# A change to a kernel

A Trainium2 kernel in raw Bass. Each change is traced through the code before it is run; then its result is given, and at the end why.

## The inputs

The reference program's inputs, by name, type and shape:

~~~text
x: float32 [16, 64, 128, 128]
L0_conv_weight: float32 [64, 64, 3, 3]
L1_conv_dictionary: float32 [1024, 512]
~~~

## The kernel

This version passes the check below. Parts that the changes do not touch are left out, as marked.

~~~python
import numpy as np
import concourse.bass as bass
from concourse import mybir
from contextlib import ExitStack
F32 = mybir.dt.float32
F16 = mybir.dt.float16
BF16 = mybir.dt.bfloat16
U32 = mybir.dt.uint32
ALU = mybir.AluOpType
ACT = mybir.ActivationFunctionType
AX = mybir.AxisListType
P = 128
CIN = 64
W = 128
PAIRS = 64
# ... lines 16 to 19 left out
ATOMS = 512
NA = ATOMS // P
KMAX = 5
T = 4
GROUPS = 2
TILES = T * GROUPS
# ... lines 26 to 31 stand in the diff
SLOTS = GROUPS * KMAX * T
GN_EPS = 1e-5
# ... lines 34 to 66 stand in the diff
    ctx = ExitStack()
    with ctx:
        def sb(name, shape, dt=F32):
            return ctx.enter_context(nc.sbuf_tensor(name, shape, dt))
        def sem(name):
            return ctx.enter_context(nc.semaphore(name))
        xa = [sb(f"xa{n}", [P, PAIRS + 2, W]) for n in range(2)]
        xn = sb("xn", [P, XN_RING, CP + 1, W + 2])
        z = sb("z", [P, 2, 2, PATCH, P])
        dn = sb("dn", [P, ND, ATOMS])
# ... lines 77 to 80 left out
        hot = sb("hot", [P, T, ATOMS], BF16)
        mask = sb("mask", [P, T, ATOMS], F16)
        ce = sb("ce", [P, KMAX, ATOMS])
        ct = sb("ct", [P, NA, T * P])
        junk = sb("junk", [P, 4, ATOMS], BF16)
        count = sb("count", [P, ATOMS], F16)
        ident = sb("ident", [P, P])
        avg = sb("avg", [P, P])
        top8 = sb("top8", [P, T, 8])
        idx8 = sb("idx8", [P, T, 8], U32)
        which = sb("which", [P, GROUPS, KMAX, T])
        hsel = sb("hsel", [P, GROUPS, KMAX, T])
        v = sb("v", [P, GROUPS, KMAX, KMAX, T])
        rd = sb("rd", [P, GROUPS, KMAX, T])
        nl = sb("nl", [P, GROUPS, KMAX, KMAX, T])
        na = sb("na", [P, GROUPS, KMAX, T])
        sq = sb("sq", [P, KMAX, T])
# ... lines 98 to 106 stand in the diff
        gen_ps = [ctx.enter_context(nc.psum_tensor(f"gen_ps{n}", [P, ATOMS], F32)) for n in range(2)]
        ct_ps = ctx.enter_context(nc.psum_tensor("ct_ps", [P, NA, P], F32))
        score = [ctx.enter_context(nc.psum_tensor(f"score{n}", [P, ATOMS], F32)) for n in range(2)]
        st_ps = ctx.enter_context(nc.psum_tensor("st_ps", [P, ATOMS], F32))
        setup(nc, ctx, sem, w_taps, atoms, ident_in, avg_in, gram, dn, dt_, wc, h, u, count, ident, avg,
              rd, gen_ps, ct_ps, st_ps)
        x_loaded = [sem(f"x_loaded{q}") for q in range(QUARTERS)]
        x_edge = [sem(f"x_edge{n}") for n in range(2)]
        vector_passed = sem("vector_passed")
# ... lines 116 to 122 stand in the diff
        xn_ready = sem("xn_ready")
        conv_done = sem("conv_done")
        x1_ready = sem("x1_ready")
        x1_stats = sem("x1_stats")
# ... lines 127 to 129 left out
        h_updated = sem("h_updated")
        h_masked = sem("h_masked")
        score_ready = sem("score_ready")
        top_found = sem("top_found")
# ... lines 134 to 142 stand in the diff
        ce_turned = sem("ce_turned")
        ct_ready = sem("ct_ready")
        recon_done = sem("recon_done")
# ... lines 146 to 163 stand in the diff
            if loop:
                return True, True, True
            return i < images, 1 <= i <= images, i >= 2
        block = ctx.enter_context(nc.Block())
        @block.sync
        def _(sp):
            for q in range(QUARTERS):
                loaded(sp, q, 0, 0)
            sp.wait_ge(x_edge[0], 16)
            for q in range(QUARTERS // 2):
                sp.wait_ge(x_loaded[q], 16)
                loaded(sp, q, 1, 1)
            def stop_until(sem_, value):
                sp.wait_ge(sem_, value)
                sp.sem_inc(sync_passed, 1)
            def period(i, par, loop=False):
                own, b, p = parts(i, loop)
# ... lines 181 to 187 stand in the diff
                        if p:
                            stop_until(out_stored[q], at(i, 16, -16))
                        elif i == 1:
                            stop_until(x_loaded[q], 16)
                            if q == QUARTERS - 1:
                                stop_until(x_edge[1], 16)
                        if not (isinstance(i, int) and i == 0):
                            loaded(sp, q, i, par)
# ... lines 196 to 202 stand in the diff
                            stop_until(out_stored[q], at(i, 16, 0))
                            loaded(sp, q, i + 1, 1 - par)
# ... lines 205 to 251 stand in the diff
                    act.wait_ge(gn_step, at(img, 2 * GN_STEPS, 2 * GN_STEPS))
                    if not (isinstance(img, int) and img == 0 and t < 2):
                        act.wait_ge(corr_done, at(img, TILES, t - 1))
                    for ph in range(2):
                        rows = xa[q][:, 1 + t * TP + ph:1 + (t + 1) * TP:2, :]
                        last = act.activation(z[:, t % 2, ph].rearrange("p j (h w) -> p h w j", h=TP // 2),
                                              rows.rearrange("p h (w j) -> p h w j", j=PATCH), ACT.Identity,
                                              scale=fac[q][:, 1, 0:1], bias=fac[q][:, 1, 1:2])
                    last.then_inc(z_ready, 1)
                elif kind == "h":
                    t, = a
                    img = i - 1 if t >= T else i
                    act.wait_ge(corr_done, at(img, TILES, t + 1))
                    if not (isinstance(img, int) and img == 0):
                        act.wait_ge(picked, at(img, GROUPS * PICKS, (t // T + 1) * PICKS - GROUPS * PICKS))
                    act.activation(h[:, t, :], gen_ps[t % 2][:], ACT.Copy).then_inc(h_ready, 1)
                elif kind == "xn":
                    c, = a
                    if c == 0:
                        act.wait_ge(gn_step, at(i, 2 * GN_STEPS, GN_STEPS))
                        for n in range(2):
                            act.wait_ge(x_edge[n], at(i, 16, 16))
                    if not (isinstance(i, int) and i == 0 and c < XN_RING):
                        act.wait_ge(conv_done, at(i, CHUNKS, c - XN_RING + 1))
                    for tau in range(2):
                        src = 1 - tau
                        ps_, pd = slice(64 * src, 64 * src + 64), slice(64 * tau, 64 * tau + 64)
                        rows = slice(c * CP + tau, c * CP + tau + CP + 1)
                        sc, bi = fac[par][ps_, 0, 0:1], fac[par][ps_, 0, 1:2]
                        act.activation(xn[pd, c % XN_RING, :, 1:W + 1], xa[par][ps_, rows, :], ACT.Identity,
                                       scale=sc, bias=bi)
                        for to, of in ((0, W - 1), (W + 1, 0)):
# ... lines 284 to 295 stand in the diff
                    if b:
                        if k > 0:
                            act.wait_ge(h_masked, at(img, LATER, (g * (KMAX - 1) + k - 1) * T + t + 1))
                        else:
                            act.wait_ge(h_ready, at(img, TILES, g * T + t + 1))
                        if not (isinstance(img, int) and img == 0 and s < 2):
# ... lines 302 to 354 stand in the diff
                        .rearrange("p h (w j) -> p j h w", j=PATCH)[:, pj]
# ... lines 356 to 378 stand in the diff
                else:
                    stop_until(gn_root, at(i, 2, n + 1))
                    dve.reciprocal(gsc[:, 5:6], gsc[:, 4:5]).then_inc(gn_step, 1)
                    after(6)
                    dve.tensor_tensor(gsc[:, 6:7], gsc[:, 3:4], gsc[:, 5:6], ALU.mult).then_inc(gn_step, 1)
                    after(7)
                    dve.tensor_scalar(gsc[:, 7:8], gsc[:, 6:7], gsc[:, 4:5], 0.5, ALU.add, ALU.mult)\
                        .then_inc(gn_step, 1)
                    after(8)
                    dve.reciprocal(fac[par][:, n, 0:1], gsc[:, 7:8]).then_inc(gn_step, 1)
                    after(9)
                    dve.tensor_scalar(fac[par][:, n, 1:2], gsc[:, 0:1], -1.0, fac[par][:, n, 0:1], ALU.mult, ALU.mult)\
                        .then_inc(gn_step, 1)
            def pursuit_step(img, g, k, between):
                base = (g * KMAX + k) * T
                later = (g * (KMAX - 1) + k - 1) * T
                picks = g * PICKS + T * sum(1 + j for j in range(k))
                def search(t):
                    n = base + t
                    stop_until(score_ready, at(img, SLOTS, n + 1))
                    dve.max(top8[:, t, :], score[n % 2][:]).then_inc(top_found, 1)
                def locate(t):
                    n = base + t
                    if k:
                        dve.wait_ge(row_loaded[t], at(img, 16 * GROUPS * (KMAX - 1), 16 * (g * (KMAX - 1) + k)))
                    stop_until(top_found, at(img, SLOTS, n + 1))
# ... lines 405 to 419 stand in the diff
                            out=junk[:, n % 4, :], in0=h[:, g * T + t, :] if j < 0 else u[:, t, j, :],
                            in1=hot[:, t, :], scale=1.0, scalar=0.0, op0=ALU.mult, op1=ALU.add,
# ... lines 422 to 430 stand in the diff
                        one_hot(t - 1)
                    locate(t)
                    if t > 0:
                        between(base + t - 1)
                        pick(t - 1)
                one_hot(T - 1)
# ... lines 437 to 483 stand in the diff
                done = g * ALG + (1 if k == 0 else 6 * k)
                dve.wait_ge(alg_step, at(img, GROUPS * ALG, done))
                for j in range(k):
                    for t in range(T):
                        if j == 0:
                            dve.wait_ge(row_loaded[t], at(img, 16 * GROUPS * (KMAX - 1), 16 * (g * (KMAX - 1) + k + 1)))
                        else:
                            dve.wait_ge(row_step, at(img, GROUPS * ROWS, rows + (j - 1) * T + t + 1))
                        dve.scalar_tensor_tensor(u[:, t, k, :], u[:, t, j, :], nl[:, g, k, j, t:t + 1], u[:, t, k, :],
                                                 ALU.mult, ALU.add).then_inc(row_step, 1)
                for t in range(T):
                    if k == 0:
                        dve.wait_ge(row_loaded[t], at(img, 16 * GROUPS * (KMAX - 1), 16 * (g * (KMAX - 1) + 1)))
                    else:
                        dve.wait_ge(row_step, at(img, GROUPS * ROWS, rows + (k - 1) * T + t + 1))
                    hh = h[:, g * T + t, :]
# ... lines 500 to 510 stand in the diff
                            for t in range(T):
# ... lines 512 to 525 stand in the diff
            def turn(img, g):
                for t in range(T):
                    n = g * T + t
                    for j in range(KMAX):
                        pe.wait_ge(ce_ready, at(img, TILES * KMAX, n * KMAX + j + 1))
                        if j == 0 and not (isinstance(img, int) and img == 0 and n == 0):
                            pe.wait_ge(ct_ready, at(img, TILES, n))
                        for a in range(NA):
                            last = pe.matmul(ct_ps[:, a, :], ce[:, j, a * P:(a + 1) * P], ident[:], is_transpose=True,
                                             start=(j == 0 and a == 0), stop=(j == KMAX - 1), skip_group_check=True)
                        last.then_inc(ce_turned, 1)
            def recon(img, g):
                for d in range(ND):
                    if d == 0:
                        pe.wait_ge(ct_ready, at(img, TILES, (g + 1) * T))
                    if d < 2:
                        after = img + 1 if g else img
                        pe.wait_ge(h_ready, at(after, TILES, (T if g else TILES) - 1 + d)
                                   if not (isinstance(after, int) and after >= images) else at(images - 1, TILES, TILES))
                    else:
                        pe.wait_ge(recon_added, at(img, GROUPS * ND, g * ND + d - 1))
# ... lines 547 to 549 left out
            def correlate(img, half):
                for t in range(half * T, half * T + T):
                    pe.wait_ge(z_ready, at(img, TILES, t + 1))
                    if t % T >= 2:
                        pe.wait_ge(h_ready, at(img, TILES, t - 1))
                    elif not (isinstance(img, int) and img == 0):
                        pe.wait_ge(recon_added, at(img, GROUPS * ND, (1 + half) * ND - GROUPS * ND - 1 + t % T))
                    elif half:
                        pe.wait_ge(h_ready, t - 1)
                    for d in range(ND):
                        last = pe.matmul(gen_ps[t % 2][:], z[:, t % 2, d // PATCH, d % PATCH, :], dn[:, d, :],
                                         start=(d == 0), stop=(d == ND - 1))
# ... lines 562 to 568 stand in the diff
                for c in range(CHUNKS):
                    pe.wait_ge(xn_ready, at(i, CHUNKS, c + 1))
                    if not (isinstance(i, int) and i == 0 and c < 2):
                        pe.wait_ge(x1_ready, at(i, CHUNKS, c - 1))
                    for m in range(2 * TAPS):
                        rows, tap = divmod(m, TAPS)
                        last = pe.matmul(conv_ps[c % 2][:], wc[:, m, :], xn[:, c % XN_RING, rows:rows + CP, tap:tap + W],
                                         start=(m == 0), stop=(m == 2 * TAPS - 1))
                    last.then_inc(conv_done, 1)
# ... lines 578 to 583 stand in the diff
                if own:
                    average(i, 0)
                    convolve(i)
                if b:
                    turn(i - 1, 0)
                if own:
                    average(i, 1)
                if b:
# ... lines 592 to 599 stand in the diff
    atoms_in = sem("atoms_in")
# ... lines 601 to 615 left out
    with nc.Block() as block:
        @block.sync
        def _(sp):
            sp.dma_start(dn[:], atoms).then_inc(atoms_in, 16)
            sp.dma_start(ident[:], ident_in).then_inc(consts_in, 16)
            sp.dma_start(avg[:], avg_in).then_inc(consts_in, 16)
            sp.wait_ge(cleared, 1)
# ... lines 623 to 629 left out
            sp.wait_ge(taps_in, 16 * 6)
            for a in range(NA):
                sp.wait_ge(gram_copied, 2 * a + 2)
                sp.dma_start(gram[a * P:(a + 1) * P, :], u[:, a, 0, :]).then_inc(gram_out, 16)
            sp.wait_ge(gram_out, 16 * NA)
        @block.gpsimd
        def _(pool):
# ... lines 637 to 640 left out
        def _(act):
            act.wait_ge(atoms_in, 16)
            for d in range(ND):
                act.activation(u[:, d // 2, d % 2, :], dn[:, d, :], ACT.Square).then_inc(squared, 1)
            act.wait_ge(summed, 1)
            act.activation(h[:, 0, :], st_ps[:], ACT.Sqrt).then_inc(rooted, 1)
            for n in range(2 * NA):
                act.wait_ge(turned, n + 1)
                a, half = divmod(n, 2)
                act.activation(dt_[:, a, half * 4:half * 4 + 4, :], ct_ps[:], ACT.Copy).then_inc(turned_copied, 1)
        @block.vector
        def _(dve):
# ... lines 653 to 658 left out
            dve.reciprocal(h[:, 2, :], h[:, 1, :]).then_inc(inverse, 1)
# ... lines 660 to 678 left out
        def _(pe):
# ... lines 680 to 721 left out
~~~

## The check

Each version is built for the chip and then run in the instruction-level simulator with its race detector on. The run must end, and the outputs must be finite and agree with the reference within bounds. A version can fail by a data race, a semaphore race, a deadlock, NaN or inf, wrong values, a read of memory that it has not written, or a refusal by the build. The simulator fills memory that was never written with NaN and refuses most reads of bytes that still belong to an earlier tile. The race detector takes semaphore waits and drains, with what follows from them, as order. Queue order serves between TensorE's matmuls and transposes, except in the row-tile case below; on another engine it does not order a compute instruction's write after an earlier compute instruction's read, whatever the distance. It also counts as data races, when nothing orders them, two engines on one PSUM bank and 32-partition quadrant, reads included; two matmuls from different row tiles of one tiling mode into one bank and quadrant; and two Pool instructions in which different Q7 cores both read or both write the same 16 partitions, the cores being counted from each operand's start partition. A wait on an engine's compute instruction covers its earlier compute instructions. Most reads of SBUF or PSUM bytes last written under another tensor's name are refused, padding included.

## Change 1, to the kernel above

~~~diff
--- before.py
+++ after.py
@@ -26,6 +26,8 @@
 TP = PAIRS // TILES
 CP = 4
 CHUNKS = PAIRS // CP
+SWEEP = 8
+SUMS = 2 * (PAIRS // SWEEP) + 2
 QUARTERS = 4
 QP = PAIRS // QUARTERS
 XN_RING = 4
@@ -34,33 +36,56 @@
 NORM_EPS = 1e-10
 DIAG_EPS = 1e-5
 GN_STEPS = 10
-PICKS = T * sum(1 + k for k in range(KMAX))
+PICKS = T * (sum(1 + k for k in range(KMAX - 1)) + 1)
 ROWS = T * sum(range(KMAX - 1))
-ALG = 1 + 6 * (KMAX - 1) - 1 + 1 + 2 * (KMAX - 1)
+ALG = 1 + 6 * (KMAX - 2) - 1
+SOLVE = 6 + 1 + 2 * (KMAX - 1)
 VECTOR_PLAN = {
-    1: [("ra", 1, 0), ("xs", 0)], 2: [("xs", 1), ("ra", 1, 1)], 3: [("ra", 1, 2), ("ra", 1, 3)],
-    4: [("ra", 1, 4), ("ra", 1, 5)], 5: [("ra", 1, 6)], 6: [("ra", 1, 7)],
-    9: [("xs", 2)], 10: [("xs", 3), ("gn", 0, 0)], 11: [("gn", 0, 1), ("gn", 0, 2)],
-    13: [("ca", 0), ("ca", 1)], 14: [("ca", 2), ("ca", 3)], 15: [("ca", 4)], 16: [("ca", 5), ("ca", 6)],
-    17: [("ca", 7), ("ca", 8)], 18: [("ca", 9)], 19: [("ca", 10)], 21: [("ca", 11)],
-    22: [("ca", 12)], 23: [("ca", 13)], 24: [("ca", 14)],
-    25: [("ca", 15), ("ce", 0, 0), ("zs",), ("gn", 1, 0)], 26: [("ce", 0, 1), ("ce", 0, 2)],
+    0: [("co", 1), ("ce", 1, 0), ("ce", 1, 1)], 1: [("ce", 1, 2)],
+    2: [("ce", 1, 3), ("ra", 1, 0), ("ra", 1, 1)], 3: [("ra", 1, 2)], 4: [("ra", 1, 3), ("ra", 1, 4)],
+    5: [("ra", 1, 5), ("ra", 1, 6)], 6: [("ra", 1, 7)], 11: [("gn", 0, 1), ("gn", 0, 2)],
+    13: [("ca", 0), ("ca", 1)], 14: [("ca", 2), ("ca", 3), ("zs", 0), ("zs", 1)], 15: [("ca", 4), ("zs", 2)],
+    16: [("ca", 5), ("ca", 6), ("zs", 3), ("zs", 4)], 17: [("ca", 7), ("ca", 8), ("zs", 5), ("zs", 6)],
+    18: [("ca", 9), ("zs", 7), ("zs", 8)], 19: [("ca", 10), ("zs", 9)], 21: [("ca", 11), ("zs", 10), ("co", 0)],
+    22: [("ca", 12), ("zs", 11)], 23: [("ca", 13), ("zs", 12)], 24: [("ca", 14), ("zs", 13)],
+    25: [("ca", 15), ("zs", 14), ("ce", 0, 0), ("zs", 15), ("gn", 1, 0)], 26: [("ce", 0, 1), ("ce", 0, 2)],
     27: [("ce", 0, 3), ("gn", 1, 1)], 28: [("gn", 1, 2)], 29: [("ra", 0, 0)], 30: [("ra", 0, 1), ("ra", 0, 2)],
     31: [("ra", 0, 3)], 32: [("ra", 0, 4), ("ra", 0, 5)], 33: [("ra", 0, 6)], 34: [("ra", 0, 7)],
 }
+POOL_PLAN = {
+    0: [("vp", 1, 3)], 16: [("vp", 0, 0)], 17: [("vp", 0, 1)], 18: [("vp", 0, 2)], 19: [("vp", 0, 3)],
+    37: [("vp", 1, 0)], 38: [("vp", 1, 1)], 39: [("vp", 1, 2)],
+}
 SCALAR_PLAN = {
-    0: [("ct", 1, 2)], 1: [("ct", 1, 3)],
-    3: [("z", 4)], 4: [("z", 5)], 7: [("h", 4), ("z", 6)], 8: [("h", 5), ("z", 7)], 9: [("h", 6)], 10: [("h", 7)],
-    11: [("rt", 0)], 12: [("xn", 0), ("xn", 1), ("xn", 2)], 13: [("xn", 3), ("xn", 4)], 14: [("xn", 5), ("xn", 6)],
-    15: [("xn", 7)], 16: [("xn", 8), ("xn", 9)], 17: [("xn", 10)], 18: [("xn", 11), ("xn", 12)],
-    20: [("xn", 13)], 22: [("xn", 14)], 23: [("xn", 15)],
-    26: [("ct", 0, 0)], 27: [("ct", 0, 1), ("ct", 0, 2)], 28: [("ct", 0, 3), ("rt", 1)],
-    30: [("z", 0)], 31: [("z", 1)], 35: [("h", 0), ("z", 2)], 36: [("h", 1), ("z", 3)],
-    37: [("h", 2)], 38: [("h", 3)],
+    0: [("vs", 1, 2), ("vs", 1, 3)], 1: [("sm", 0), ("ct", 1, 0)], 2: [("ct", 1, 1), ("ct", 1, 2)],
+    3: [("ct", 1, 3), ("z", 4)], 4: [("z", 5), ("sm", 1)], 5: [("sm", 2)], 6: [("sm", 3), ("me",), ("sv", 0)],
+    7: [("h", 4), ("z", 6), ("sv", 1)], 8: [("h", 5), ("z", 7), ("sv", 2)], 9: [("h", 6), ("sv", 3), ("va",)],
+    10: [("h", 7)], 11: [("rt", 0)], 12: [("xn", 0), ("xn", 1), ("xn", 2)], 13: [("xn", 3), ("xn", 4)],
+    14: [("xn", 5), ("xn", 6)], 15: [("xn", 7)], 16: [("xn", 8), ("xn", 9)], 17: [("vs", 0, 0), ("xn", 10)],
+    18: [("vs", 0, 1), ("xn", 11), ("xn", 12)], 19: [("vs", 0, 2)], 20: [("xn", 13), ("vs", 0, 3)],
+    22: [("xn", 14)], 23: [("xn", 15)], 26: [("ct", 0, 0)], 27: [("ct", 0, 1), ("ct", 0, 2)],
+    28: [("ct", 0, 3), ("rt", 1)], 30: [("z", 0)], 31: [("z", 1)], 35: [("h", 0), ("z", 2)],
+    36: [("h", 1), ("z", 3)], 37: [("h", 2)], 38: [("h", 3), ("vs", 1, 0)], 39: [("vs", 1, 1)],
 }
-OWN = ("xs", "ca", "zs", "gn", "xn", "rt")
+OWN = ("sm", "me", "sv", "va", "ca", "zs", "gn", "xn", "rt")
+def lag(what, s):
+    kind, n = what[0], what[-1]
+    if kind in OWN or (kind in "zh" and n < T):
+        return 0
+    return 2 if kind not in "zh" and what[1] == 1 and s < SLOTS // 2 else 1
+class Image:
+    def __init__(self, turn, n):
+        self.turn, self.n = turn, n
+    def __sub__(self, less):
+        return Image(self.turn, self.n - less)
+    def __add__(self, more):
+        return Image(self.turn, self.n + more)
+def number(image):
+    return image if isinstance(image, int) else image.turn * 2 + image.n
 def at(image, per_image, n):
-    return image * per_image + n
+    if isinstance(image, int):
+        return image * per_image + n
+    return image.turn * (2 * per_image) + (image.n * per_image + n)
 def preact_conv_pursuit(nc, x, w_taps, atoms, ident_in, avg_in, out):
     images = x.shape[0]
     gram = nc.dram_tensor("gram_rows", (ATOMS, ATOMS), F32).ap()
@@ -98,9 +123,15 @@
         ss = sb("ss", [P, T])
         dd = sb("dd", [P, T])
         xc = sb("xc", [P, GROUPS, KMAX, T])
+        sq_last = sb("sq_last", [P, KMAX - 1, T])
+        ss_last = sb("ss_last", [P, T])
+        dd_last = sb("dd_last", [P, T])
         tmp = sb("tmp", [P, KMAX, T])
-        bn = [sb(f"bn{n}", [P, CHUNKS, 6]) for n in range(2)]
-        mv = sb("mv", [P, 2])
+        bn = sb("bn", [P, CHUNKS, 6])
+        mv = sb("mv", [P, 2, 2])
+        minus_mean = sb("minus_mean", [P, 1])
+        sums = sb("sums", [P, 2, PAIRS // SWEEP])
+        junk_sums = sb("junk_sums", [P, SWEEP, W], BF16)
         gsc = sb("gsc", [P, 8])
         fac = [sb(f"fac{n}", [P, 2, 2]) for n in range(2)]
         conv_ps = [ctx.enter_context(nc.psum_tensor(f"conv_ps{n}", [P, CP, W], F32)) for n in range(2)]
@@ -116,7 +147,7 @@
         pool_passed = sem("pool_passed")
         sync_passed = sem("sync_passed")
         out_stored = [sem(f"out_stored{q}") for q in range(QUARTERS)]
-        x_stats = sem("x_stats")
+        x_sums = sem("x_sums")
         gn_step = sem("gn_step")
         gn_sum = sem("gn_sum")
         gn_root = sem("gn_root")
@@ -134,9 +165,13 @@
         atom_found = sem("atom_found")
         which_ready = sem("which_ready")
         hot_ready = sem("hot_ready")
+        mask_started = sem("mask_started")
         mask_ready = sem("mask_ready")
         picked = sem("picked")
         alg_step = sem("alg_step")
+        v_product = sem("v_product")
+        v_summed = sem("v_summed")
+        solve_step = sem("solve_step")
         row_step = sem("row_step")
         row_loaded = [sem(f"row_loaded{t}") for t in range(T)]
         ce_ready = sem("ce_ready")
@@ -146,18 +181,18 @@
         recon_added = sem("recon_added")
         LATER = SLOTS - GROUPS * T
         def loaded(eng, q, image, par):
-            eng.dma_start(xa[par][:, 1 + q * QP:1 + (q + 1) * QP, :], x[image][:, q * QP:(q + 1) * QP, :])\
+            eng.dma_start(xa[par][:, 1 + q * QP:1 + (q + 1) * QP, :], x[number(image)][:, q * QP:(q + 1) * QP, :])\
                 .then_inc(x_loaded[q], 16)
             if q == 0:
-                eng.dma_start(xa[par][:, PAIRS + 1, :], x[image][:, 0, :]).then_inc(x_edge[0], 16)
+                eng.dma_start(xa[par][:, PAIRS + 1, :], x[number(image)][:, 0, :]).then_inc(x_edge[0], 16)
             if q == QUARTERS - 1:
-                eng.dma_start(xa[par][:, 0, :], x[image][:, PAIRS - 1, :]).then_inc(x_edge[1], 16)
+                eng.dma_start(xa[par][:, 0, :], x[number(image)][:, PAIRS - 1, :]).then_inc(x_edge[1], 16)
         def periods(eng, period):
             period(0, 0)
             period(1, 1)
             with eng.Fori(0, (images - 2) // 2) as j:
-                period(j * 2 + 2, 0, True)
-                period(j * 2 + 3, 1, True)
+                period(Image(j, 2), 0, True)
+                period(Image(j, 3), 1, True)
             period(images, 0)
             period(images + 1, 1)
         def parts(i, loop):
@@ -181,7 +216,7 @@
                 if p:
                     stop_until(recon_added, at(i, 2 * ND, -2 * ND))
                     for q in (2, 3):
-                        sp.dma_start(out[i - 2][:, q * QP:(q + 1) * QP, :], xa[par][:, 1 + q * QP:1 + (q + 1) * QP, :])\
+                        sp.dma_start(out[number(i - 2)][:, q * QP:(q + 1) * QP, :], xa[par][:, 1 + q * QP:1 + (q + 1) * QP, :])\
                             .then_inc(out_stored[q], 16)
                 if own:
                     for q in (2, 3):
@@ -196,7 +231,7 @@
                 if b:
                     stop_until(recon_added, at(i, 2 * ND, -ND))
                     for q in (0, 1):
-                        sp.dma_start(out[i - 1][:, q * QP:(q + 1) * QP, :],
+                        sp.dma_start(out[number(i - 1)][:, q * QP:(q + 1) * QP, :],
                                      xa[1 - par][:, 1 + q * QP:1 + (q + 1) * QP, :]).then_inc(out_stored[q], 16)
                     if loop or i + 1 < images:
                         for q in (0, 1):
@@ -205,47 +240,72 @@
             period(0, 0)
             period(1, 1)
             with sp.Fori(0, (images - 4) // 2) as j:
-                period(j * 2 + 2, 0, True)
-                period(j * 2 + 3, 1, True)
+                period(Image(j, 2), 0, True)
+                period(Image(j, 3), 1, True)
             for i in range(images - 2, images + 2):
                 period(i, i % 2)
             for q in range(QUARTERS):
                 sp.wait_ge(out_stored[q], 16 * images)
         @block.gpsimd
         def _(pool):
+            def stop_until(sem_, value):
+                pool.wait_ge(sem_, value)
+                pool.sem_inc(pool_passed, 1)
+            def extra(what, i, par, back):
+                kind, *a = what
+                if kind == "vp":
+                    g, t = a
+                    pool.wait_ge(hot_ready, at(i - back, SLOTS, (g * KMAX + KMAX - 1) * T + t + 1))
+                    for j in range(KMAX - 1):
+                        pool.tensor_tensor(u[:, t, j, :], u[:, t, j, :], hot[:, t, :], ALU.mult).then_inc(v_product, 1)
             def period(i, par, loop=False):
-                _, b, _ = parts(i, loop)
-                if not b:
-                    return
+                here = own, b, p = parts(i, loop)
                 img = i - 1
                 for g in range(GROUPS):
                     for k in range(KMAX):
+                        for t in range(T if b and k > 0 else 0):
+                            n = (g * (KMAX - 1) + k - 1) * T + t
+                            pool.wait_ge(h_updated, at(img, LATER, n + 1))
+                            if k > 1:
+                                pool.wait_ge(mask_ready, at(img, TILES * (KMAX - 2),
+                                                            (g * (KMAX - 2) + k - 2) * T + t + 1))
+                            pool.tensor_tensor(h[:, g * T + t, :], h[:, g * T + t, :], mask[:, t, :], ALU.mult)\
+                                .then_inc(h_masked, 1)
                         for t in range(T):
-                            if k > 0:
-                                n = (g * (KMAX - 1) + k - 1) * T + t
-                                pool.wait_ge(h_updated, at(img, LATER, n + 1))
-                                pool.tensor_tensor(h[:, g * T + t, :], h[:, g * T + t, :], mask[:, t, :], ALU.mult)\
-                                    .then_inc(h_masked, 1)
-                        for t in range(T if k < KMAX - 1 else 0):
                             n = (g * KMAX + k) * T + t
-                            pool.wait_ge(atom_found, at(img, SLOTS, n + 1))
-                            pool.sem_inc(pool_passed, 1)
-                            pool.indirect_dma_start(u[:, t, k, :], None, gram,
-                                                    bass.IndirectOffsetOnAxis(ap=idx8[:, t, 0:1], axis=0))\
-                                .then_inc(row_loaded[t], 16)
+                            if b and k < KMAX - 1:
+                                stop_until(atom_found, at(img, SLOTS, n + 1))
+                                if k == 0 and not (isinstance(img, int) and img == 0 and g == 0):
+                                    stop_until(v_summed, at(img, TILES * (KMAX - 1), (g * T + t + 1 - T) * (KMAX - 1)))
+                                pool.indirect_dma_start(u[:, t, k, :], None, gram,
+                                                        bass.IndirectOffsetOnAxis(ap=idx8[:, t, 0:1], axis=0))\
+                                    .then_inc(row_loaded[t], 16)
+                            if b and 0 < k < KMAX - 1:
+                                pool.wait_ge(hot_ready, at(img, SLOTS, n + 1))
+                                pool.tensor_tensor(mask[:, t, :], mask[:, t, :], hot[:, t, :], ALU.subtract)\
+                                    .then_inc(mask_ready, 1)
+                            for what in POOL_PLAN.get(n, ()):
+                                if here[lag(what, n)]:
+                                    extra(what, i, par, lag(what, n))
             periods(pool, period)
         @block.scalar
         def _(act):
-            def extra(what, i, par):
+            def extra(what, i, par, back):
                 kind, *a = what
                 if kind == "ct":
                     g, t = a
-                    img = i - 2 if g and t >= 2 else i - 1
+                    img = i - back
                     n = g * T + t
                     act.wait_ge(ce_turned, at(img, TILES * KMAX, (n + 1) * KMAX))
                     if not (isinstance(img, int) and img == 0 and g == 0):
                         act.wait_ge(recon_done, at(img, GROUPS * ND, g * ND))
                     act.activation(ct[:, :, t * P:(t + 1) * P], ct_ps[:], ACT.Copy).then_inc(ct_ready, 1)
+                elif kind == "vs":
+                    g, t = a
+                    for j in range(KMAX - 1):
+                        act.wait_ge(v_product, at(i - back, TILES * (KMAX - 1), (g * T + t) * (KMAX - 1) + j + 1))
+                        act.activation(u[:, t, j, :], u[:, t, j, :], ACT.Copy,
+                                       accum_out=v[:, g, KMAX - 1, j, t:t + 1]).then_inc(v_summed, 1)
                 elif kind == "z":
                     t, = a
                     img, q = (i - 1, 1 - par) if t >= T else (i, par)
@@ -284,12 +344,35 @@
                             last = act.activation(xn[pd, c % XN_RING, :, to:to + 1],
                                                   xa[par][ps_, rows, of:of + 1], ACT.Identity, scale=sc, bias=bi)
                     last.then_inc(xn_ready, 1)
+                elif kind in ("sm", "sv"):
+                    q, = a
+                    sweep = kind == "sv"
+                    act.wait_ge(x_loaded[q], at(i, 16, 16))
+                    for n in range(q * QP // SWEEP, (q + 1) * QP // SWEEP):
+                        m = sweep * (PAIRS // SWEEP + 2) + n
+                        if m or not isinstance(i, int) or i:
+                            act.wait_ge(x_sums, at(i, SUMS, m))
+                        act.activation(junk_sums[:], xa[par][:, 1 + n * SWEEP:1 + (n + 1) * SWEEP, :],
+                                       ACT.Square if sweep else ACT.Identity,
+                                       bias=minus_mean[:, 0:1] if sweep else 0.0,
+                                       accum_out=sums[:, sweep, n:n + 1]).then_inc(x_sums, 1)
+                elif kind == "me":
+                    n = PAIRS // SWEEP
+                    for dst, scale in ((minus_mean[:, 0:1], -1.0 / (PAIRS * W)), (mv[:, 0, 0:1], 1.0 / (PAIRS * W))):
+                        act.wait_ge(x_sums, at(i, SUMS, n))
+                        act.activation(junk_sums[:, 0, 0:PAIRS // SWEEP], sums[:, 0, :], ACT.Identity, scale=scale,
+                                       accum_out=dst).then_inc(x_sums, 1)
+                        n += 1
+                elif kind == "va":
+                    act.wait_ge(x_sums, at(i, SUMS, SUMS))
+                    act.activation(junk_sums[:, 0, 0:PAIRS // SWEEP], sums[:, 1, :], ACT.Identity, scale=1.0 / (PAIRS * W),
+                                   accum_out=mv[:, 0, 1:2]).then_inc(gn_step, 1)
                 elif kind == "rt":
                     n, = a
                     act.wait_ge(gn_step, at(i, 2 * GN_STEPS, n * GN_STEPS + 5))
                     act.activation(gsc[:, 4:5], gsc[:, 3:4], ACT.Sqrt).then_inc(gn_root, 1)
             def period(i, par, loop=False):
-                own, b, p = parts(i, loop)
+                here = own, b, p = parts(i, loop)
                 img = i - 1
                 for s in range(SLOTS):
                     g, k, t = s // (KMAX * T), s // T % KMAX, s % T
@@ -302,53 +385,25 @@
                             act.wait_ge(atom_found, at(img, SLOTS, s - 1))
                         act.activation(score[s % 2][:], h[:, g * T + t, :], ACT.Abs).then_inc(score_ready, 1)
                     for what in SCALAR_PLAN.get(s, ()):
-                        first = what[0] in OWN or (what[0] in "zh" and what[1] < T)
-                        second = what[0] in "zh" and what[1] >= T or what[0] == "ct" and what[1] == 0
-                        if own if first else b if second else p:
-                            extra(what, i, par)
-                if b:
-                    for t in (0, 1):
-                        extra(("ct", 1, t), i, par)
+                        if here[lag(what, s)]:
+                            extra(what, i, par, lag(what, s))
             periods(act, period)
         @block.vector
         def _(dve):
             def stop_until(sem_, value):
                 dve.wait_ge(sem_, value)
                 dve.sem_inc(vector_passed, 1)
-            def extra(what, i, par):
+            def extra(what, i, par, back):
                 kind, *a = what
-                if kind == "xs":
-                    q, = a
-                    dve.wait_ge(x_loaded[q], at(i, 16, 16))
-                    for c in range(q * CHUNKS // QUARTERS, (q + 1) * CHUNKS // QUARTERS):
-                        dve.bn_stats(bn[0][:, c, :], xa[par][:, 1 + c * CP:1 + (c + 1) * CP, :]).then_inc(x_stats, 1)
-                elif kind == "ca":
+                if kind == "ca":
                     c, = a
                     dve.wait_ge(conv_done, at(i, CHUNKS, c + 1))
                     dve.wait_ge(xn_ready, at(i, CHUNKS, min(c + 2, CHUNKS)))
                     dst = xa[par][:, 1 + c * CP:1 + (c + 1) * CP, :]
                     dve.tensor_tensor(dst, conv_ps[c % 2][:], dst, ALU.add).then_inc(x1_ready, 1)
-                    if c > 0:
-                        x1_stat(i, par, c - 1)
-                elif kind == "zs":
-                    x1_stat(i, par, CHUNKS - 1)
-                elif kind == "gn":
-                    gn_part(i, par, *a)
-                elif kind == "ce":
-                    g, t = a
-                    img = i - 1
-                    n = g * T + t
-                    for j in range(KMAX):
-                        if t == 0 and j == 0:
-                            dve.wait_ge(which_ready, at(img, GROUPS * KMAX, (g + 1) * KMAX))
-                            dve.wait_ge(alg_step, at(img, GROUPS * ALG, (g + 1) * ALG))
-                        if not (isinstance(img, int) and img == 0 and n == 0):
-                            dve.wait_ge(ce_turned, at(img, TILES * KMAX, (n - 1) * KMAX + j + 1))
-                        dve.tensor_scalar(ce[:, j, :], count[:], which[:, g, j, t:t + 1], xc[:, g, j, t:t + 1],
-                                          ALU.is_equal, ALU.mult).then_inc(ce_ready, 1)
                 elif kind == "ra":
                     g, d = a
-                    img, q = (i - 2, par) if g else (i - 1, 1 - par)
+                    img, q = i - back, par if back == 2 else 1 - par
                     ph, pj = divmod(d, PATCH)
                     half = PAIRS // GROUPS
                     dst = xa[q][:, 1 + g * half + ph:1 + (g + 1) * half:2, :]\
@@ -356,23 +411,41 @@
                     dve.wait_ge(recon_done, at(img, GROUPS * ND, g * ND + d + 1))
                     dve.tensor_tensor(dst, gen_ps[d % 2][:].rearrange("p (h w) -> p h w", h=half // 2), dst, ALU.add)\
                         .then_inc(recon_added, 1)
+                elif kind == "zs":
+                    x1_stat(i, par, *a)
+                elif kind == "gn":
+                    gn_part(i, par, *a)
+                elif kind == "co":
+                    coefficients(i - back, *a)
+                elif kind == "ce":
+                    g, t = a
+                    img = i - back
+                    n = g * T + t
+                    for j in range(KMAX):
+                        if t == 0 and j == 0:
+                            dve.wait_ge(which_ready, at(img, GROUPS * KMAX, (g + 1) * KMAX))
+                            dve.wait_ge(solve_step, at(img, GROUPS * SOLVE, (g + 1) * SOLVE))
+                        if not (isinstance(img, int) and img == 0 and n == 0):
+                            dve.wait_ge(ce_turned, at(img, TILES * KMAX, (n - 1) * KMAX + j + 1))
+                        dve.tensor_scalar(ce[:, j, :], count[:], which[:, g, j, t:t + 1], xc[:, g, j, t:t + 1],
+                                          ALU.is_equal, ALU.mult).then_inc(ce_ready, 1)
             def x1_stat(i, par, c):
                 stop_until(x1_ready, at(i, CHUNKS, c + 1))
-                dve.bn_stats(bn[1][:, c, :], xa[par][:, 1 + c * CP:1 + (c + 1) * CP, :]).then_inc(x1_stats, 1)
+                dve.bn_stats(bn[:, c, :], xa[par][:, 1 + c * CP:1 + (c + 1) * CP, :]).then_inc(x1_stats, 1)
             def gn_part(i, par, n, part):
                 base = n * GN_STEPS
                 def after(step):
                     dve.wait_ge(gn_step, at(i, 2 * GN_STEPS, base + step))
                 if part == 0:
-                    stop_until(x1_stats if n else x_stats, at(i, CHUNKS, CHUNKS))
-                    dve.bn_aggr(mv[:], bn[n][:].rearrange("p c s -> p (c s)")).then_inc(gn_step, 1)
+                    stop_until(x1_stats, at(i, CHUNKS, CHUNKS))
+                    dve.bn_aggr(mv[:, 1, :], bn[:].rearrange("p c s -> p (c s)")).then_inc(gn_step, 1)
                 elif part == 1:
                     dve.wait_ge(gn_sum, at(i, 4, 2 * n + 1))
                     dve.tensor_copy(gsc[:, 0:1], st_ps[:, 0:1]).then_inc(gn_step, 1)
                     after(2)
-                    dve.tensor_tensor(gsc[:, 1:2], mv[:, 0:1], gsc[:, 0:1], ALU.subtract).then_inc(gn_step, 1)
+                    dve.tensor_tensor(gsc[:, 1:2], mv[:, n, 0:1], gsc[:, 0:1], ALU.subtract).then_inc(gn_step, 1)
                     after(3)
-                    dve.scalar_tensor_tensor(gsc[:, 2:3], gsc[:, 1:2], gsc[:, 1:2], mv[:, 1:2], ALU.mult, ALU.add)\
+                    dve.scalar_tensor_tensor(gsc[:, 2:3], gsc[:, 1:2], gsc[:, 1:2], mv[:, n, 1:2], ALU.mult, ALU.add)\
                         .then_inc(gn_step, 1)
                     dve.wait_ge(gn_sum, at(i, 4, 2 * n + 2))
                     dve.tensor_scalar(gsc[:, 3:4], st_ps[:, 1:2], GN_EPS, None, ALU.add).then_inc(gn_step, 1)
@@ -405,15 +478,18 @@
                     dve.max_index(idx8[:, t, :], top8[:, t, :], score[n % 2][:]).then_inc(atom_found, 1)
                 def one_hot(t):
                     dve.wait_ge(atom_found, at(img, SLOTS, base + t + 1))
+                    if k == 0 and not (isinstance(img, int) and img == 0 and g == 0):
+                        dve.wait_ge(v_product, at(img, TILES * (KMAX - 1), (g * T + t + 1 - T) * (KMAX - 1)))
                     dve.tensor_scalar(hot[:, t, :], count[:], idx8[:, t, 0:1], None, ALU.is_equal)\
                         .then_inc(hot_ready, 1)
                     if k == 0:
                         dve.tensor_scalar(mask[:, t, :], count[:], idx8[:, t, 0:1], None, ALU.not_equal)\
-                            .then_inc(mask_ready, 1)
+                            .then_inc(mask_started, 1)
                 def pick(t):
-                    n = picks + t * (k + 1)
+                    count_here = k + 1 if k < KMAX - 1 else 1
+                    n = picks + t * count_here
                     dve.wait_ge(hot_ready, at(img, SLOTS, base + t + 1))
-                    for j in range(-1, k):
+                    for j in range(-1, count_here - 1):
                         if not (isinstance(img, int) and img == 0 and n < 4):
                             dve.wait_ge(picked, at(img, GROUPS * PICKS, n - 3))
                         dve.tensor_tensor_reduce(
@@ -422,9 +498,6 @@
                             accum_out=hsel[:, g, k, t:t + 1] if j < 0 else v[:, g, k, j, t:t + 1])\
                             .then_inc(picked, 1)
                         n += 1
-                    if 0 < k < KMAX - 1:
-                        dve.tensor_tensor(mask[:, t, :], mask[:, t, :], hot[:, t, :], ALU.subtract)\
-                            .then_inc(mask_ready, 1)
                 for t in range(T):
                     search(t)
                     if t > 0:
@@ -437,47 +510,54 @@
                 dve.tensor_copy(which[:, g, k, :], idx8[:, :, 0]).then_inc(which_ready, 1)
                 between(base + T - 1)
                 pick(T - 1)
+            def factor_row(g, k, wait, step, n, squares, total, pivot):
+                wait(n)
+                dve.scalar_tensor_tensor(nl[:, g, k, 0:k, :], v[:, g, k, 0:k, :], -1.0, rd[:, g, 0:k, :],
+                                         ALU.mult, ALU.mult).then_inc(step, 1)
+                wait(n + 1)
+                dst = squares[:, 0:k, :] if k > 1 else total[:].rearrange("p (a t) -> p a t", a=1)
+                dve.tensor_tensor(dst, nl[:, g, k, 0:k, :], v[:, g, k, 0:k, :], ALU.mult).then_inc(step, 1)
+                n += 2
+                wait(n)
+                if k > 1:
+                    dve.tensor_reduce(total[:], squares[:, 0:k, :].rearrange("p j t -> p t j"), axis=AX.X, op=ALU.add)\
+                        .then_inc(step, 1)
+                    n += 1
+                    wait(n)
+                dve.tensor_scalar(pivot[:], total[:], 1.0, DIAG_EPS, ALU.add, ALU.max).then_inc(step, 1)
+                wait(n + 1)
+                dve.reciprocal(rd[:, g, k, :], pivot[:]).then_inc(step, 1)
+                wait(n + 2)
+                dve.scalar_tensor_tensor(na[:, g, k, :], hsel[:, g, k, :], -1.0, rd[:, g, k, :], ALU.mult, ALU.mult)\
+                    .then_inc(step, 1)
             def algebra(img, g, k):
-                n = g * ALG + (1 + 6 * (k - 1) - 1 if k > 1 else k)
-                def after(step):
-                    dve.wait_ge(alg_step, at(img, GROUPS * ALG, step))
                 dve.wait_ge(picked, at(img, GROUPS * PICKS, g * PICKS + T * sum(1 + j for j in range(k + 1))))
                 if k == 0:
                     dve.tensor_scalar(na[:, g, 0, :], hsel[:, g, 0, :], -1.0, None, ALU.mult).then_inc(alg_step, 1)
                     return
-                after(n)
-                dve.scalar_tensor_tensor(nl[:, g, k, 0:k, :], v[:, g, k, 0:k, :], -1.0, rd[:, g, 0:k, :],
-                                         ALU.mult, ALU.mult).then_inc(alg_step, 1)
-                after(n + 1)
-                dst = sq[:, 0:k, :] if k > 1 else ss[:].rearrange("p (a t) -> p a t", a=1)
-                dve.tensor_tensor(dst, nl[:, g, k, 0:k, :], v[:, g, k, 0:k, :], ALU.mult).then_inc(alg_step, 1)
-                n += 2
-                after(n)
-                if k > 1:
-                    dve.tensor_reduce(ss[:], sq[:, 0:k, :].rearrange("p j t -> p t j"), axis=AX.X, op=ALU.add)\
-                        .then_inc(alg_step, 1)
-                    n += 1
-                    after(n)
-                dve.tensor_scalar(dd[:], ss[:], 1.0, DIAG_EPS, ALU.add, ALU.max).then_inc(alg_step, 1)
-                after(n + 1)
-                dve.reciprocal(rd[:, g, k, :], dd[:]).then_inc(alg_step, 1)
-                after(n + 2)
-                dve.scalar_tensor_tensor(na[:, g, k, :], hsel[:, g, k, :], -1.0, rd[:, g, k, :], ALU.mult, ALU.mult)\
-                    .then_inc(alg_step, 1)
+                def wait(n):
+                    dve.wait_ge(alg_step, at(img, GROUPS * ALG, n))
+                factor_row(g, k, wait, alg_step, g * ALG + (1 + 6 * (k - 1) - 1 if k > 1 else 1), sq, ss, dd)
             def coefficients(img, g):
-                n = (g + 1) * ALG - 1 - 2 * (KMAX - 1)
-                def after(step):
-                    dve.wait_ge(alg_step, at(img, GROUPS * ALG, step))
-                after(n)
-                dve.tensor_scalar(xc[:, g], na[:, g], -1.0, None, ALU.mult).then_inc(alg_step, 1)
+                n = g * SOLVE
+                def wait(n):
+                    dve.wait_ge(solve_step, at(img, GROUPS * SOLVE, n))
+                dve.wait_ge(alg_step, at(img, GROUPS * ALG, (g + 1) * ALG))
+                dve.wait_ge(picked, at(img, GROUPS * PICKS, (g + 1) * PICKS))
+                stop_until(v_summed, at(img, TILES * (KMAX - 1), (g + 1) * T * (KMAX - 1)))
+                factor_row(g, KMAX - 1, wait if g else lambda n: wait(n) if n else None, solve_step, n,
+                           sq_last, ss_last, dd_last)
+                n += 6
+                wait(n)
+                dve.tensor_scalar(xc[:, g], na[:, g], -1.0, None, ALU.mult).then_inc(solve_step, 1)
                 n += 1
                 for k in range(KMAX - 1, 0, -1):
-                    after(n)
+                    wait(n)
                     dve.tensor_tensor(tmp[:, 0:k, :], nl[:, g, k, 0:k, :],
-                                      xc[:, g, k:k + 1, :].to_broadcast([P, k, T]), ALU.mult).then_inc(alg_step, 1)
-                    after(n + 1)
+                                      xc[:, g, k:k + 1, :].to_broadcast([P, k, T]), ALU.mult).then_inc(solve_step, 1)
+                    wait(n + 1)
                     dve.tensor_tensor(xc[:, g, 0:k, :], xc[:, g, 0:k, :], tmp[:, 0:k, :], ALU.add)\
-                        .then_inc(alg_step, 1)
+                        .then_inc(solve_step, 1)
                     n += 2
             def project(img, g, k):
                 rows = g * ROWS + T * sum(range(k))
@@ -500,11 +580,11 @@
                     dve.scalar_tensor_tensor(hh, u[:, t, k, :], na[:, g, k, t:t + 1], hh, ALU.mult, ALU.add)\
                         .then_inc(h_updated, 1)
             def period(i, par, loop=False):
-                own, b, p = parts(i, loop)
+                here = own, b, p = parts(i, loop)
                 def between(s):
                     for what in VECTOR_PLAN.get(s, ()):
-                        if own if what[0] in OWN else b if what[1] == 0 else p:
-                            extra(what, i, par)
+                        if here[lag(what, s)]:
+                            extra(what, i, par, lag(what, s))
                 for g in range(GROUPS):
                     for k in range(KMAX):
                         if not b:
@@ -512,14 +592,9 @@
                                 between((g * KMAX + k) * T + t)
                             continue
                         pursuit_step(i - 1, g, k, between)
-                        algebra(i - 1, g, k)
                         if k < KMAX - 1:
+                            algebra(i - 1, g, k)
                             project(i - 1, g, k)
-                    if b:
-                        coefficients(i - 1, g)
-                if b:
-                    for t in range(T):
-                        extra(("ce", 1, t), i, par)
             periods(dve, period)
         @block.tensor
         def _(pe):
@@ -562,7 +637,7 @@
                     last.then_inc(corr_done, 1)
             def average(i, n):
                 pe.wait_ge(gn_step, at(i, 2 * GN_STEPS, n * GN_STEPS + 1))
-                pe.matmul(st_ps[:, 0:1], avg[:], mv[:, 0:1], start=True, stop=True).then_inc(gn_sum, 1)
+                pe.matmul(st_ps[:, 0:1], avg[:], mv[:, n, 0:1], start=True, stop=True).then_inc(gn_sum, 1)
                 pe.wait_ge(gn_step, at(i, 2 * GN_STEPS, n * GN_STEPS + 4))
                 pe.matmul(st_ps[:, 1:2], avg[:], gsc[:, 2:3], start=True, stop=True).then_inc(gn_sum, 1)
             def convolve(i):
@@ -578,6 +653,7 @@
             def period(i, par, loop=False):
                 own, b, p = parts(i, loop)
                 if p:
+                    turn(i - 2, 1)
                     recon(i - 2, 1)
                 if b:
                     correlate(i - 1, 1)
@@ -592,8 +668,6 @@
                     recon(i - 1, 0)
                 if own:
                     correlate(i, 0)
-                if b:
-                    turn(i - 1, 1)
             periods(pe, period)
 def setup(nc, ctx, sem, w_taps, atoms, ident_in, avg_in, gram, dn, dt_, wc, h, u, count, ident, avg,
           rd, gen_ps, ct_ps, st_ps):
~~~

### Trace

**Step 1. Hunks in order.**
- Constants: SWEEP=8, SUMS=18. PICKS drops to 4·(1+2+3+4+1)=44. ALG=1+18−1=18, SOLVE=15.
- Plans: `xs` leaves the Vector plan. `sm`, `me`, `sv`, `va` and `vs` enter the Scalar plan. A Pool plan with `vp` is new. Group 1's `ce` and `ct` move to slots 0 to 3 of the next period.
- `lag`, `Image`, `number` and `at` choose the image and the counter value.
- Buffers: `sq_last`, `ss_last`, `dd_last`, `minus_mean`, `sums`, `junk_sums`; `bn` becomes single, `mv` gets two rows. Semaphores: `x_sums` for `x_stats`, `mask_started`, `v_product`, `v_summed`, `solve_step`.
- Sync: only image numbering changes.
- Pool: mask subtraction, in-place products `u*hot`, a wait on `v_summed` before the row DMA.
- Scalar: sums of those products and first-norm statistics.
- Vector: the k=4 pick is shortened, `factor_row` is factored out, `coefficients` is moved.
- TensorE: `turn(i-2, 1)` moves to the head of the period; `average` reads `mv[:, n, 0:1]`.

**Step 2. `lag`.** `("vs",1,2)` at slot 0 has `what[1] == 1` and s<20, so lag 2. `("vs",1,0)` at slot 38 has lag 1. `("ce",1,0)` at slot 0 has lag 2. `("z",4)` has lag 1 and `("z",0)` lag 0. `("me",)` is in OWN. For period images+1, `here` is (False, False, True), and Pool's plan loop still runs. The images chosen are consistent.

**Step 3. The `x_sums` count.** `sm` gives 8 increments, waiting m=0..7. `me` waits 8, then 9, and brings the count to 10. `sv` has m=10..17 and ends at 18. `va` waits 18 and increments `gn_step`. Could the next image's `sm` overwrite `junk_sums` before `va` has written it? Its `x_sums` wait does not cover `va`, but `rt` on the same queue waits `gn_step` n·10+5, a value that needs `va`'s increment. That line orders it.

**Step 4. `gn_step` with two incrementing engines.** `va` makes the first increment of an image. The preceding image's 20 are seen by ScalarE in `z`, `act.wait_ge(gn_step, at(img, 2 * GN_STEPS, 2 * GN_STEPS))`. VectorE's next increment waits `gn_sum`, whose matmul waits step 1. The increments form one chain.

**Step 5. `hot` and `mask` with Pool reading them.** In group 1, k=0, `one_hot(0)` overwrites `hot[:,0]`. Pool's products are covered by `v_product` ≥ (4+0+1−4)·4=4. VectorE's own k=4 picks are no longer followed by `algebra`'s wait on `picked`. `locate` waits `top_found` of a later `dve.max`, and that wait covers the earlier picks. At k=1..3 Pool reads `mask[t]` for `h` and then writes it. Between them stands `pool.wait_ge(hot_ready, ...)`, which follows `atom_found`, `score_ready` and `h_masked` of that very read. For k>1 the `mask_ready` values (g·3+k−2)·4+t+1 match three rounds of subtractions.

**Step 6. `u` reloaded.** Period i, slot 0: Pool waits `v_summed` at img·32−12, which is the previous image's tile 4 complete. At t=3 the value is img·32, requiring `vs(1,3)`. ScalarE issues that at slot 0, after score 0. Its product `vp(1,3)` is issued by Pool at slot 0 after `atom_found` 1, which needs only score 0. VectorE's search(1) comes after locate(0), so no circle arises here. In group 0, `vs(0,0)` at slot 17 needs `hot` of slot 16, set after search of slot 17, whose score precedes that extra. It holds.

**Step 7. Group 1's turn.** `co 1` and `ce(1,0)` run at VectorE's between(0), after search(1) and so after score 1. `ct(1,0)` at ScalarE slot 1 follows score 1 and `sm 0`. `sm 0` needs quarter 0 of image i, which sync loads in period i−1. No circle here either.

**Step 8. Quarters 2 and 3 of the new image.** The `sm` extra waits `act.wait_ge(x_loaded[q], at(i, 16, 16))`. The plan has `5: [("sm", 2)]` and `6: [("sm", 3), ("me",), ("sv", 0)]`. When can quarter 2 of image i arrive?

Sync's prologue loads all of image 0 and quarters 0 and 1 of image 1. For i≥2, quarters 2 and 3 go into the same `xa[par]` that held image i−2. Sync first runs `stop_until(recon_added, at(i, 2 * ND, -2 * ND))`. It then stores out quarters 2 and 3, waits `out_stored[q]`, and calls `loaded(sp, q, i, par)`. The eight `ra` entries of a group give ND=8, so the wait for i=2 is `recon_added` ≥ 16: both groups of image 0, `("ra",1,7)` included. The Vector plan puts that entry at slot 6, with `("ra",1,5)` and `("ra",1,6)` at slot 5.

**Step 9. Period 2 by hand, slots 4 to 7 (g=0, k=1, base=4).** ScalarE at slot 5 issues score 5 and then waits for `x_loaded[2]` ≥ 48. At that point the semaphore stands at 32, from images 0 and 1. Scores 6 and 7 are behind this wait on the same in-order queue.

VectorE reaches between(base+t−1) in trip t, after search(t). For between(5), t=2: search(2) runs `stop_until(score_ready, at(img, SLOTS, n + 1))` with n=6, so it needs score 6. `ra(1,5)`, `ra(1,6)` and `ra(1,7)` stand behind that wait. By between(4) VectorE has added at most `ra(1,0)` to `ra(1,4)`, so `recon_added` is 8+5=13, below 16.

The circle is ScalarE `sm 2` → load of quarter 2 → sync's `recon_added` 16 → VectorE `ra(1,5..7)` → score 6 → ScalarE behind `sm 2`.

**Step 10. Can anything break the circle?** `x_loaded[2]` can reach 48 only through sync's load of image 2, since no other printed engine loads `xa`. The `score_ready` increment comes only from ScalarE's slot loop, after the extras of slot 5. Does period 2 have own, b and p all true? The first Fori runs (images−2)//2 trips with `loop=True`, where `parts` returns all three; sync's (images−4)//2 points to at least four images. In the former placement `xs` 2 sat at VectorE slot 9, after `ra(1,7)`, and ScalarE never waited for this quarter. Periods 0 and 1 escape: the first has no earlier image, and in the second the load waits only on `x_loaded[q]` ≥ 16.

**Step 11. Remaining places.** `mv[:, n, 0:1]` is written by `me` for n=0 and by `bn_aggr` for n=1 before use. `xc` is read in `ce` after `solve_step` (g+1)·15, and `coefficients` makes 6+1+8=15 increments. `v[:, g, 4]` is read after `v_summed`. Pool's operands are all in SBUF or, for `gram`, in DRAM, so the rule that GpSimd cannot reach PSUM is kept. `sums[:, sweep, ...]` indexes with a bool; how the builder takes that is not shown.

**Step 12. Weighing.** The circle of steps 8 to 10 is met on every schedule in the third period, through waits all printed. No unordered access was found in the first two periods. The forecast is a hang, with ScalarE waiting on `x_loaded[2]`, VectorE on `score_ready` and sync on `recon_added`.

Verdict before the run: it deadlocks (chance of passing: 4 in 100).

### Result

The version deadlocked.

~~~text
DeadlockException: Deadlock detected!
simulate(): machine quiescent with 22 timeline(s) still parked — deadlock:
  Core 0: SP waits for DVE, DVE waits for ACT, ACT waits for SP.
  The program has branches, so an instruction said to be still to come may never run.
  Core 0: SP is stuck at I-303 (EventSemaphore, just before kernel.py:219): recon_added (Sem162) is 13 and must be >= 16. DVE I-5972 (TensorTensor, kernel.py:412) adds 1 on each pass of its loop, and DVE is stuck in that loop at I-6053; 55 more instructions would add to it.
  Core 0: DVE is stuck at I-6053 (EventSemaphore, just before kernel.py:472): score_ready (Sem141) is 46 and must be >= 47. ACT I-2890 (Activation, kernel.py:386) adds 1 on each pass of its loop, and ACT is stuck in that loop at I-3018; 119 more instructions would add to it.
  Core 0: ACT is stuck at I-3018 (RegisterAlu, just before kernel.py:355): x_loaded2 (Sem117) is 32 and must be >= 48. SP I-328 (DMACopy, kernel.py:184) would a
~~~

## Trying a fix

Steps 8 to 10 found this circle: SP at `recon_added` 13 of 16, DVE at `score_ready` 46 of 47, ACT at `x_loaded2` 32 of 48; the last line is cut. `("sm", 2)` must follow score 7, which `ra(1,7)` needs; every later sum moves with it.

~~~diff
--- before.py
+++ after.py
@@ -59,7 +59,7 @@
 SCALAR_PLAN = {
     0: [("vs", 1, 2), ("vs", 1, 3)], 1: [("sm", 0), ("ct", 1, 0)], 2: [("ct", 1, 1), ("ct", 1, 2)],
-    3: [("ct", 1, 3), ("z", 4)], 4: [("z", 5), ("sm", 1)], 5: [("sm", 2)], 6: [("sm", 3), ("me",), ("sv", 0)],
-    7: [("h", 4), ("z", 6), ("sv", 1)], 8: [("h", 5), ("z", 7), ("sv", 2)], 9: [("h", 6), ("sv", 3), ("va",)],
-    10: [("h", 7)], 11: [("rt", 0)], 12: [("xn", 0), ("xn", 1), ("xn", 2)], 13: [("xn", 3), ("xn", 4)],
+    3: [("ct", 1, 3), ("z", 4)], 4: [("z", 5), ("sm", 1)],
+    7: [("h", 4), ("z", 6), ("sm", 2)], 8: [("h", 5), ("z", 7), ("sm", 3)], 9: [("h", 6), ("me",), ("sv", 0), ("sv", 1)],
+    10: [("h", 7), ("sv", 2), ("sv", 3), ("va",)], 11: [("rt", 0)], 12: [("xn", 0), ("xn", 1), ("xn", 2)], 13: [("xn", 3), ("xn", 4)],
     14: [("xn", 5), ("xn", 6)], 15: [("xn", 7)], 16: [("xn", 8), ("xn", 9)], 17: [("vs", 0, 0), ("xn", 10)],
     18: [("vs", 0, 1), ("xn", 11), ("xn", 12)], 19: [("vs", 0, 2)], 20: [("xn", 13), ("vs", 0, 3)],
~~~

ScalarE now issues score 7 before it waits for quarter 2, so VectorE can finish `ra(1,7)` at slot 6 and sync can reload. The order `sm`, `me`, `sv`, `va` is unchanged, so the `x_sums` counts hold, and `va` still precedes `rt` at slot 11, where VectorE waits for its average. The main risk is a race later in the third period that the hang hid. Chance of passing: 77 in 100.

The patched version passed the check.

The run confirms that with `("sm", 2)` behind score 7 the circle is gone, and that no second fault stood behind it in the check; a chip did not run the patched version. The patch cures the fault by placement alone: no wait or count changes. It gives up the earlier start of these sums, and `va` moves from slot 9 to slot 10, closer to `rt` at slot 11.

## Why change 1 failed

The rule comes from the code and the message: an engine must not wait on something that needs a later instruction of its own queue. Before the change VectorE took the statistics of quarters 2 and 3 at slots 9 and 10, behind `("ra", 1, 7)` in its own queue.

A chip would hang too: the Trainium skill's PSUM page makes ScalarE's queue strict FIFO, and its page on debugging hangs lists unsatisfiable waits as a cause.

The trace in hindsight. Step 9 decided it, on the load condition of step 8, and step 12 named the three parked engines rightly.

One side remark in step 10 is false: "the load waits only on `x_loaded[q]` ≥ 16". In period 1, quarter 3 also waits `stop_until(x_edge[1], 16)`. The conclusion for that period stands. In step 7, "which sync loads in period i−1" holds only from image 2 on: the prologue loads quarter 0 of images 0 and 1, as step 8 states. That step's conclusion stands too.

The doubt of step 11, `sums[:, sweep, ...]` with a bool index, is settled for builder and simulator: the patched version keeps that line and passes. No second fault was named, and none showed.

To carry over. When a wait moves within an in-order queue or to another engine's queue, trace everything that the awaited event needs, and check that none of it needs an instruction queued behind the wait; here `("sm", 2)` had to follow score 7, which `("ra", 1, 7)` needs.
